# A change to a kernel

A Trainium2 kernel in Tile. Each change is traced through the code before it is run; then its result is given, and at the end why.

## The inputs

From the reference program:

~~~python
kernel_name = 'mk_conv_preact_d2_conv_nhwc192_62bd21'
~~~

The reference program's inputs, by name, type and shape:

~~~text
x: float32 [8, 56, 56, 192]
L0_conv_p_w: float32 [576, 192]
L0_conv_p_b: float32 [576]
L0_conv_q_w: float32 [576, 192]
L0_conv_q_b: float32 [576]
L0_conv_v_w: float32 [576, 192]
L0_conv_v_b: float32 [576]
L0_conv_o_w: float32 [192, 576]
L0_conv_o_b: float32 [192]
L0_conv_slope: float32 [1, 576]
L0_conv_t1_w0: float32 [32, 1]
L0_conv_t1_b0: float32 [32]
L0_conv_t1_ws: float32 [3, 32, 32]
L0_conv_t1_bs: float32 [3, 32]
L0_conv_t1_wo: float32 [576, 32]
L0_conv_t1_bo: float32 [576]
L0_conv_t2_w0: float32 [32, 1]
L0_conv_t2_b0: float32 [32]
L0_conv_t2_ws: float32 [3, 32, 32]
L0_conv_t2_bs: float32 [3, 32]
L0_conv_t2_wo: float32 [576, 32]
L0_conv_t2_bo: float32 [576]
L1_conv_W_in: float32 [768, 192]
L1_conv_conv_w: float32 [384, 1, 3, 3]
L1_conv_conv_b: float32 [384]
L1_conv_x_proj_weight: float32 [8, 44, 384]
L1_conv_dt_projs_weight: float32 [8, 384, 12]
L1_conv_dt_projs_bias: float32 [8, 384]
L1_conv_A_logs: float32 [3072, 16]
L1_conv_Ds: float32 [3072]
L1_conv_ln_w: float32 [384]
L1_conv_ln_b: float32 [384]
L1_conv_W_out: float32 [192, 384]
~~~

## The kernel

This version passes the check below. Lines that stand in the diff are not repeated here, as marked.

~~~python
from contextlib import ExitStack
import numpy as np
import concourse.bacc as bacc
import concourse.bass as bass
import concourse.tile as tile
from concourse import mybir
from concourse._compat import with_exitstack
from concourse.bass_utils import run_bass_kernel_spmd
from concourse.masks import make_identity
F32 = mybir.dt.float32
AF = mybir.ActivationFunctionType
ALU = mybir.AluOpType
PSUM = bass.MemoryType.PSUM
DRAM = bass.MemoryType.DRAM
HW = 56
L = HW * HW
C = 192
CP = 96
NT = 7
T = L // NT
RT = T // HW
D1 = 576
DC = 72
NCH = D1 // DC
LAGS = 2 * HW - 1
RPE = 32
LAMBDA = 0.95
DI = 384
# ... lines 29 to 48 stand in the diff
    nc = tc.nc
    B = out.shape[0]
    const = ctx.enter_context(tc.tile_pool(name="const", bufs=1))
    small = ctx.enter_context(tc.tile_pool(name="small", bufs=2))
    dram = ctx.enter_context(tc.tile_pool(name="dram", bufs=1, space=DRAM))
    def load(name, pool=const):
        t = pool.tile(list(a[name].shape), F32, name=name, tag=name)
        nc.sync.dma_start(t, a[name])
        return t
    ident = const.tile([128, 128], F32, name="ident")
    make_identity(nc, ident)
    gmat = load("gmat")
    eps = const.tile([128, 1], F32, name="eps")
    nc.vector.memset(eps, 1e-5)
    gstat = const.tile([CP, B, 2, 2], F32, name="gstat")
    x1d = [dram.tile([CP, 2, L], F32, name=f"x1d{b}") for b in range(B)]
    def group_stats(src, mean, rstd, ps_pool, tag):
        st = small.tile([CP, 2, NT, 6], F32, name="gst")
        mv = small.tile([CP, 2, 2], F32, name="gmv")
        for c in range(2):
            for t in range(NT):
                nc.vector.bn_stats(st[:, c, t, :], src[:, c, t * T : (t + 1) * T])
            nc.vector.bn_aggr(mv[:, c, :], st[:, c])
        pm = ps_pool.tile([CP, 2], F32, name="pm", tag=tag)
        nc.tensor.matmul(pm, gmat, mv[:, :, 0], start=True, stop=True)
        nc.vector.tensor_copy(mean, pm)
        dv = small.tile([CP, 2], F32, name="gdv")
        nc.vector.tensor_sub(dv, mv[:, :, 0], mean)
        nc.vector.tensor_mul(dv, dv, dv)
        nc.vector.tensor_add(dv, dv, mv[:, :, 1])
        pv = ps_pool.tile([CP, 2], F32, name="pv", tag=tag)
        nc.tensor.matmul(pv, gmat, dv, start=True, stop=True)
        sd = small.tile([CP, 2], F32, name="gsd")
        nc.scalar.activation(sd, pv, AF.Sqrt, bias=eps[:CP])
        nc.vector.reciprocal(rstd, sd)
    with ExitStack() as l0:
        w0 = l0.enter_context(tc.tile_pool(name="w0", bufs=1))
        big = l0.enter_context(tc.tile_pool(name="big", bufs=1))
        two = l0.enter_context(tc.tile_pool(name="two", bufs=2))
        ps = l0.enter_context(tc.tile_pool(name="ps", bufs=2, space=PSUM))
        po_pool = l0.enter_context(tc.tile_pool(name="po", bufs=1, space=PSUM))
        wq, wv, wp, wo = (load(n, w0) for n in ("q_wT", "v_wT", "p_wT", "o_wT"))
        qb, vb, pb = (load(n, w0) for n in ("q_b", "v_b", "p_b"))
        ob = load("o_b", w0)
        ad = dram.tile([2, D1, LAGS], F32, name="ad")
        td = dram.tile([2, HW, D1, HW], F32, name="td")
        with tc.tile_pool(name="rpe", bufs=1) as rp:
            lags = load("lags", rp)
            sl = load("slope", rp)
            nc.vector.tensor_scalar(sl, sl, 0.0, 1.0, ALU.max, ALU.min)
            nc.vector.tensor_scalar(sl, sl, 1.0 - LAMBDA, LAMBDA, ALU.mult, ALU.add)
            zero = rp.tile([DC, HW - 1], F32, name="zero")
            nc.vector.memset(zero, 0.0)
            decay = rp.tile([DC, NCH, LAGS], F32, name="decay")
            nc.vector.memset(decay[:, :, HW - 1 : HW], 1.0)
            for ch in range(NCH):
                nc.vector.tensor_tensor_scan(
                    decay[:, ch, HW:],
                    sl[:, ch : ch + 1].to_broadcast([DC, HW - 1]),
                    zero,
                    1.0,
                    ALU.mult,
                    ALU.add,
                )
                nc.vector.tensor_copy(decay[:, ch, HW - 2 :: -1], decay[:, ch, HW:])
            for ax, t in enumerate(("t1", "t2")):
                m = {n: load(f"{t}_{n}", rp) for n in ("w0", "b0", "ws", "bs", "wo", "bo")}
                r = rp.tile([RPE, LAGS], F32, name="r0", bufs=2)
                nc.scalar.activation(r, lags, AF.Relu, bias=m["b0"], scale=m["w0"])
                for i in range(3):
                    pr = ps.tile([RPE, LAGS], F32, name="pr", tag="proj")
                    nc.tensor.matmul(pr, m["ws"][:, i, :], r, start=True, stop=True)
                    r = rp.tile([RPE, LAGS], F32, name="r0", bufs=2)
                    nc.scalar.activation(r, pr, AF.Relu, bias=m["bs"][:, i : i + 1])
                am = rp.tile([DC, NCH, LAGS], F32, name="am", bufs=2)
                for ch in range(NCH):
                    pa = ps.tile([DC, LAGS], F32, name="pa", tag="proj")
                    nc.tensor.matmul(
                        pa, m["wo"][:, ch * DC : (ch + 1) * DC], r, start=True, stop=True
                    )
                    nc.vector.scalar_tensor_tensor(
                        am[:, ch, :], pa, m["bo"][:, ch : ch + 1], decay[:, ch, :], ALU.add, ALU.mult
                    )
                nc.sync.dma_start(ad[ax].rearrange("(c p) l -> p c l", p=DC), am)
                for j in range(HW):
                    eng = nc.sync if j % 2 else nc.scalar
                    eng.dma_start(td[ax, j], ad[ax, :, HW - 1 - j : LAGS - j])
        lh = [big.tile([120, DC, HW], F32, name=f"lh{i}") for i in range(2)]
        rh = [big.tile([120, DC, HW], F32, name=f"rh{i}") for i in range(2)]
        for t in lh + rh:
            nc.gpsimd.memset(t[32:64], 0.0)
        for b in range(B):
            acc = big.tile([CP, 2, L], F32, name="acc")
            for c in range(2):
                nc.sync.dma_start(acc[:, c, :], a["x"][b, c])
            mean = small.tile([CP, 2], F32, name="mean0")
            rstd = small.tile([CP, 2], F32, name="rstd0")
            group_stats(acc, mean, rstd, ps, "proj")
            xn = big.tile([CP, 2, L], F32, name="xn")
            for c in range(2):
                nc.vector.tensor_scalar(
                    xn[:, c], acc[:, c], mean[:, c : c + 1], rstd[:, c : c + 1], ALU.subtract, ALU.mult
                )
                nc.vector.tensor_scalar(acc[:, c], acc[:, c], ob[:, c : c + 1], None, ALU.add)
            def project(w, bias, ch, t, name):
                pp = ps.tile([DC, T], F32, name="pp", tag="proj")
                for c in range(2):
                    nc.tensor.matmul(
                        pp,
                        w[:, c, ch * DC : (ch + 1) * DC],
                        xn[:, c, t * T : (t + 1) * T],
                        start=(c == 0),
                        stop=(c == 1),
                    )
                s = two.tile([DC, T], F32, name=name)
                nc.scalar.activation(s, pp, AF.Silu, bias=bias[:, ch : ch + 1])
                return s
            for ch in range(NCH):
                lt, rt = lh[ch % 2], rh[ch % 2]
                nc.sync.dma_start(lt[0:HW], td[0, :, ch * DC : (ch + 1) * DC, :])
                nc.sync.dma_start(rt[64 : 64 + HW], td[1, :, ch * DC : (ch + 1) * DC, :])
                qv = two.tile([DC, L], F32, name="qv")
                for t in range(NT):
                    q = project(wq, qb, ch, t, "q")
                    v = project(wv, vb, ch, t, "v")
                    nc.vector.tensor_mul(qv[:, t * T : (t + 1) * T], q, v)
                for g in range(8):
                    pt = ps.tile([HW, 7, DC], F32, name="pt", tag="turn")
                    for i in range(7):
                        h = g * 7 + i
                        nc.tensor.transpose(
                            pt[:, i, :], qv[:, h * HW : (h + 1) * HW], ident[:DC, :DC]
                        )
                    nc.scalar.copy(
                        rt[0:HW, :, g * 7 : g * 7 + 7], pt.rearrange("p h d -> p d h")
                    )
                for g in range(8):
                    pt = ps.tile([HW, 7, DC], F32, name="pt", tag="turn")
                    for i in range(7):
                        nc.tensor.transpose(pt[:, i, :], qv[:, g * 7 + i :: HW], ident[:DC, :DC])
                    nc.vector.tensor_copy(
                        lt[64 : 64 + HW, :, g * 7 : g * 7 + 7], pt.rearrange("p w d -> p d w")
                    )
                o = big.tile([HW, DC, HW], F32, name="o")
                for g in range(DC // 9):
                    pz = ps.tile([HW, 9, HW], F32, name="pz", tag="toep")
                    for i in range(9):
                        d = g * 9 + i
                        nc.tensor.matmul(pz[:, i, :], lt[:, d, :], rt[:, d, :], start=True, stop=True)
                    if g % 2:
                        nc.vector.tensor_copy(o[:, g * 9 : g * 9 + 9, :], pz)
                    else:
                        nc.scalar.copy(o[:, g * 9 : g * 9 + 9, :], pz)
                for t in range(NT):
                    p = project(wp, pb, ch, t, "p")
                    pt = ps.tile([DC, T], F32, name="pt", tag="turn")
                    for i in range(RT):
                        nc.tensor.transpose(
                            pt[:, i * HW : (i + 1) * HW], o[:, :, t * RT + i], ident[:HW, :HW]
                        )
                    g = two.tile([DC, T], F32, name="g")
                    nc.vector.tensor_mul(g, p, pt)
                    po = po_pool.tile([CP, 2, 512], F32, name="po")
                    for c in range(2):
                        nc.tensor.matmul(
                            po[:, c, :T], wo[:, ch, c * CP : (c + 1) * CP], g, start=True, stop=True
                        )
                    sl_ = slice(t * T, (t + 1) * T)
                    nc.vector.tensor_add(acc[:, :, sl_], acc[:, :, sl_], po[:, :, :T])
# ... lines 218 to 232 stand in the diff
    nc.vector.tensor_scalar(anf, anf, -1.0, None, ALU.mult)
    ds = load("Ds", w1)
    dsum = w1.tile([128, NB], F32, name="dsum")
# ... lines 236 to 445 stand in the diff
    def split(v, p):
        v = np.asarray(v, np.float32)
        return t(np.swapaxes(v.reshape(-1, p, *v.shape[1:]), 0, 1))
    a = {}
    x = np.asarray(i["x"], np.float32)
    a["x"] = t(x.reshape(x.shape[0], L, 2, CP).transpose(0, 2, 3, 1))
    for n in "qvp":
        a[f"{n}_wT"] = split(np.asarray(i[f"L0_conv_{n}_w"]).T, CP)
        a[f"{n}_b"] = split(i[f"L0_conv_{n}_b"], DC)
    a["o_wT"] = split(np.asarray(i["L0_conv_o_w"]).T, DC)
    a["o_b"] = split(i["L0_conv_o_b"], CP)
    a["slope"] = split(np.asarray(i["L0_conv_slope"])[0], DC)
    for n in ("t1", "t2"):
        p = f"L0_conv_{n}_"
        a[f"{n}_w0"] = t(i[p + "w0"])
        a[f"{n}_b0"] = t(np.asarray(i[p + "b0"])[:, None])
        a[f"{n}_ws"] = t(np.asarray(i[p + "ws"]).transpose(2, 0, 1))
        a[f"{n}_bs"] = t(np.asarray(i[p + "bs"]).T)
        a[f"{n}_wo"] = t(np.asarray(i[p + "wo"]).T)
        a[f"{n}_bo"] = split(i[p + "bo"], DC)
    p = "L1_conv_"
    a["W_inT"] = split(np.asarray(i[p + "W_in"]).T, CP)
    a["conv_w"] = split(np.asarray(i[p + "conv_w"]).reshape(DI, 9), 128)
    for n in ("conv_b", "ln_w", "ln_b"):
        a[n] = split(i[p + n], 128)
# ... lines 471 to 479 stand in the diff
    a["Ds"] = t(np.asarray(i[p + "Ds"]).reshape(K, NB, 128).transpose(2, 0, 1))
    a["W_outT"] = split(np.asarray(i[p + "W_out"]).T, 128)
    a["gmat"] = np.kron(np.eye(CP // 6), np.full((6, 6), 1 / 6)).astype(np.float32)
    lag = np.arange(1 - HW, HW, dtype=np.float32)
    a["lags"] = t(np.broadcast_to(np.where(lag < 0, -HW - lag, lag), (RPE, LAGS)))
    return a
def kernel(**inputs):
    arrays = _laid_out(inputs)
    nc = bacc.Bacc("TRN2", target_bir_lowering=False, num_devices=1)
    aps = {
        n: nc.dram_tensor(f"in_{n}", v.shape, F32, kind="ExternalInput").ap() for n, v in arrays.items()
    }
    B = arrays["x"].shape[0]
    out = nc.dram_tensor("out_y", (B, 2, CP, L), F32, kind="ExternalOutput").ap()
    with tile.TileContext(nc) as tc:
        conv_kernel(tc, aps, out)
    r = run_bass_kernel_spmd(nc, [{f"in_{n}": v for n, v in arrays.items()}], core_ids=[0])
    y = np.asarray(r.results[0]["out_y"])
    return np.ascontiguousarray(y.transpose(0, 3, 1, 2)).reshape(B, HW, HW, C)
~~~

## The check

Each version is built for the chip and then run in the instruction-level simulator with its race detector on. The run must end, and the outputs must be finite and agree with the reference within bounds. A version can fail by a data race, a semaphore race, a deadlock, NaN or inf, wrong values, a read of memory that it has not written, or a refusal by the build. The simulator fills memory that was never written with NaN and refuses most reads of bytes that still belong to an earlier tile. Tile gives a tile its slot at its first write; tiles of one tag take their slots in the order in which the code first writes them, while other ready work may be reordered; a deadlock over slots is found when the kernel is built.

## Change 1, to the kernel above

~~~diff
--- before.py
+++ after.py
@@ -29,20 +29,20 @@
 NB = DI // 128
 K = 8
 N = 16
+HN = N // 2
 R = 12
-NC = 8
-LC = L // NC
-RC = LC // HW
 XR = 64
+W = 127
+NG = -(-L // (4 * W))
 DIRS = {
-    0: (False, 1, False),
-    4: (False, 1, True),
-    3: (False, 0, False),
-    7: (False, 0, True),
-    1: (True, 1, False),
-    6: (True, 1, False),
-    5: (True, 1, True),
-    2: (True, 1, True),
+    0: (0, False, 0),
+    4: (0, True, 2),
+    3: (1, False, 0),
+    7: (1, True, 2),
+    1: (2, False, 0),
+    6: (2, False, 1),
+    5: (2, True, 1),
+    2: (2, True, 2),
 }
 @with_exitstack
 def conv_kernel(ctx: ExitStack, tc: tile.TileContext, a: dict, out: bass.AP):
@@ -218,15 +218,9 @@
             group_stats(acc, gstat[:, b, :, 0], gstat[:, b, :, 1], ps, "proj")
             nc.sync.dma_start(x1d[b], acc)
     w1 = ctx.enter_context(tc.tile_pool(name="w1", bufs=1))
-    img = ctx.enter_context(tc.tile_pool(name="img", bufs=1))
-    scr = ctx.enter_context(tc.tile_pool(name="scr", bufs=1))
-    pre = ctx.enter_context(tc.tile_pool(name="pre", bufs=2))
-    wk = ctx.enter_context(tc.tile_pool(name="wk", bufs=3))
-    bcd = ctx.enter_context(tc.tile_pool(name="bcd", bufs=3, space=DRAM))
-    py = ctx.enter_context(tc.tile_pool(name="py", bufs=2, space=PSUM))
-    pm = ctx.enter_context(tc.tile_pool(name="pm", bufs=2, space=PSUM))
-    win, xpw, wout = load("W_inT", w1), load("x_proj", w1), load("W_outT", w1)
-    cw, cb, lnw, lnb = (load(n, w1) for n in ("conv_w", "conv_b", "ln_w", "ln_b"))
+    xpw = load("x_proj", w1)
+    cw, cb, lnw, lnb, pxb = (load(n, w1) for n in ("conv_w", "conv_b", "ln_w", "ln_b", "px_bias"))
+    diag = load("diag", w1)
     an = load("A_logs", w1)
     anf = an.rearrange("p k d n -> p (k d n)")
     nc.scalar.activation(anf, anf, AF.Exp)
@@ -236,210 +230,400 @@
     nc.vector.tensor_reduce(
         dsum, ds.rearrange("p k d -> p d k"), mybir.AxisListType.X, ALU.add
     )
-    ones = w1.tile([128, 128], F32, name="ones")
-    nc.vector.memset(ones, 1.0 / DI)
-    dts = [w1.tile([R + 1, LC], F32, name=f"dts{i}") for i in range(2)]
-    for t in dts:
-        nc.gpsimd.memset(t, 1.0)
-    def lines(t, c0, cols, flip, n_lines, parity):
-        i0 = c0 + (parity - c0) % 2
-        n = (c0 + n_lines - i0 + 1) // 2
-        v = t.rearrange("p d (h w) -> p d h w", w=HW)
-        if cols:
-            v = v.rearrange("p d h w -> p d w h")
-        v = v[:, :, i0 : i0 + 2 * n - 1 : 2, :]
-        return v[:, :, :, ::-1] if flip else v
+    xod = [[dram.tile([128, NB, L], F32, name=f"xo{b}_{o}") for o in range(3)] for b in range(B)]
+    yod = [[dram.tile([128, NB, L], F32, name=f"yo{b}_{o}") for o in range(3)] for b in range(B)]
+    def halves(t):
+        return t.rearrange("p d (h w) -> p d h w", w=HW)
     for b in range(B):
-        def normed(t):
-            x1 = pre.tile([CP, 2, T], F32, name="x1", tag="xs")
+        def normed(pool, t):
+            x1 = pool.tile([CP, 2, T], F32, name="x1")
             nc.sync.dma_start(x1, x1d[b][:, :, t * T : (t + 1) * T])
-            xn = pre.tile([CP, 2, T], F32, name="x1n", tag="du")
+            xn = pool.tile([CP, 2, T], F32, name="x1n")
             for c in range(2):
                 nc.vector.tensor_scalar(
                     xn[:, c], x1[:, c], gstat[:, b, c, 0:1], gstat[:, b, c, 1:2], ALU.subtract, ALU.mult
                 )
             return x1, xn
-        xc = img.tile([128, NB, L], F32, name="xc")
-        for d in range(NB):
-            xp = scr.tile([128, HW + 2, HW + 2], F32, name="xp", tag="scr")
-            for edge in (xp[:, 0, :], xp[:, HW + 1, :], xp[:, :, 0], xp[:, :, HW + 1]):
-                nc.gpsimd.memset(edge, 0.0)
+        with ExitStack() as st:
+            one = st.enter_context(tc.tile_pool(name="prep1", bufs=1))
+            pre = st.enter_context(tc.tile_pool(name="prep", bufs=2))
+            pm = st.enter_context(tc.tile_pool(name="pp", bufs=4, space=PSUM))
+            win = one.tile([CP, 2, 2 * DI], F32, name="win")
+            nc.sync.dma_start(win, a["W_inT"])
+            xp = [one.tile([128, HW + 2, HW + 2], F32, name=f"xp{d}") for d in range(NB)]
+            dg = one.tile([128, NB, 9, 128], F32, name="dg")
+            for d in range(NB):
+                for edge in (xp[d][:, 0, :], xp[d][:, HW + 1, :], xp[d][:, :, 0], xp[d][:, :, HW + 1]):
+                    nc.gpsimd.memset(edge, 0.0)
+                for j in range(9):
+                    nc.vector.tensor_scalar(
+                        dg[:, d, j, :], ident, cw[:, d, j : j + 1], None, ALU.mult
+                    )
             for t in range(NT):
-                _, xn = normed(t)
-                pp = pm.tile([128, T], F32, name="pp", tag="pm")
+                _, xn = normed(pre, t)
+                for d in range(NB):
+                    pp = pm.tile([128, T], F32, name="pp")
+                    for c in range(2):
+                        nc.tensor.matmul(
+                            pp, win[:, c, d * 128 : (d + 1) * 128], xn[:, c], start=(c == 0), stop=(c == 1)
+                        )
+                    nc.scalar.copy(
+                        xp[d][:, 1 + t * RT : 1 + (t + 1) * RT, 1 : HW + 1],
+                        pp.rearrange("p (h w) -> p h w", w=HW),
+                    )
+            xc = one.tile([128, NB, L], F32, name="xc")
+            xcv = xc.rearrange("p d (h w) -> p d h w", w=HW)
+            for t in range(NT):
+                for d in range(NB):
+                    pc = pm.tile([128, RT, HW], F32, name="pc", tag="pp")
+                    for j in range(9):
+                        dy, dx = divmod(j, 3)
+                        nc.tensor.matmul(
+                            pc,
+                            dg[:, d, j, :],
+                            xp[d][:, t * RT + dy : t * RT + dy + RT, dx : dx + HW],
+                            start=(j == 0),
+                            stop=(j == 8),
+                        )
+                    nc.scalar.activation(
+                        xc[:, d, t * T : (t + 1) * T],
+                        pc.rearrange("p h w -> p (h w)"),
+                        AF.Silu,
+                        bias=cb[:, d : d + 1],
+                    )
+                for o in range(2):
+                    xo = pre.tile([128, NB, T], F32, name=f"xo{o}")
+                    for par in range(2):
+                        src = xcv[:, :, t * RT + par : (t + 1) * RT : 2, :]
+                        dst = halves(xo)[:, :, par::2, :]
+                        if par != o:
+                            src = src[:, :, :, ::-1]
+                        if o:
+                            nc.gpsimd.tensor_copy(dst, src)
+                        else:
+                            nc.vector.tensor_copy(dst, src)
+                    nc.sync.dma_start(xod[b][o][:, :, t * T : (t + 1) * T], xo)
+            xct = xcv.rearrange("p d h w -> p d w h")
+            for t in range(NT):
+                xo = pre.tile([128, NB, T], F32, name="xo2", tag="xo0")
+                for par in range(2):
+                    src = xct[:, :, t * RT + par : (t + 1) * RT : 2, :]
+                    dst = halves(xo)[:, :, par::2, :]
+                    if par:
+                        nc.gpsimd.tensor_copy(dst, src[:, :, :, ::-1])
+                    else:
+                        nc.vector.tensor_copy(dst, src)
+                nc.sync.dma_start(xod[b][2][:, :, t * T : (t + 1) * T], xo)
+        with ExitStack() as st:
+            one = st.enter_context(tc.tile_pool(name="scan1", bufs=1))
+            pre = st.enter_context(tc.tile_pool(name="front", bufs=2))
+            one_ = st.enter_context(tc.tile_pool(name="front1", bufs=1))
+            blk = st.enter_context(tc.tile_pool(name="blk", bufs=4))
+            hp = st.enter_context(tc.tile_pool(name="hp", bufs=5))
+            cbp = st.enter_context(tc.tile_pool(name="cbp", bufs=2))
+            cdp = st.enter_context(tc.tile_pool(name="cdp", bufs=3, space=DRAM))
+            pb = st.enter_context(tc.tile_pool(name="pb", bufs=3, space=PSUM))
+            pmisc = st.enter_context(tc.tile_pool(name="pmisc", bufs=1, space=PSUM))
+            pyp = st.enter_context(tc.tile_pool(name="pyp", bufs=1, space=PSUM))
+            ysn = one.tile([128, NB, L], F32, name="ysn")
+            das = [one.tile([128, 2, HN, W + 1], F32, name=f"da{i}") for i in range(3)]
+            for t in das:
+                nc.gpsimd.memset(t[:, :, :, 0], 0.0)
+            yp2 = [pyp.tile([128, 2, 256], F32, name="yps")]
+            n_da = 0
+            def front(k, g):
+                o, rev, _ = DIRS[k]
+                nch = 4 if g < L // (4 * W) else 1
+                u0 = g * 4 * W
+                n = nch * W
+                m = min(n, L - u0)
+                p0 = L - u0 - m if rev else u0
+                f = {"nch": nch, "m": m, "u0": u0, "p0": p0}
+                xs = pre.tile([128, NB, 4 * W], F32, name="xs")
+                lo = n - m if rev else 0
+                if m < n:
+                    z = slice(0, n - m) if rev else slice(m, n)
+                    nc.gpsimd.memset(xs[:, :, z], 0.0)
+                nc.sync.dma_start(xs[:, :, lo : lo + m], xod[b][o][:, :, p0 : p0 + m])
+                f["xs"] = xs
+                def turned(v):
+                    return v[..., ::-1] if rev else v
+                px = pmisc.tile([XR, 512], F32, name="px", tag="misc")
+                for d in range(NB):
+                    nc.tensor.matmul(
+                        px[:, :n], xpw[:, d, k, :], xs[:, d, :n], start=(d == 0), stop=(d == NB - 1)
+                    )
+                pxs = pre.tile([XR, 4 * W], F32, name="pxs")
+                nc.scalar.activation(pxs[:, :n], turned(px[:, :n]), AF.Identity, bias=pxb)
+                yield f
+                dtw = f_dtw[k]
+                delta = pre.tile([128, NB, 4 * W], F32, name="delta")
+                for d in range(NB):
+                    pd = pmisc.tile([128, 512], F32, name="pd", tag="misc")
+                    nc.tensor.matmul(
+                        pd[:, :n], dtw[:, d * 128 : (d + 1) * 128], pxs[0 : R + 1, :n], start=True, stop=True
+                    )
+                    nc.scalar.activation(delta[:, d, :n], pd[:, :n], AF.Softplus)
+                f["delta"] = delta
+                yield f
+                cd = cdp.tile([2, N, 2 * W], F32, name="cd")
+                ns = (nch + 1) // 2
+                w2 = n // ns
+                f["cb"] = []
+                for s in range(ns):
+                    nc.sync.dma_start(cd[s, :, :w2], pxs[48 : 48 + N, s * w2 : (s + 1) * w2])
+                def broadcast(s):
+                    cbt = cbp.tile([128, N, 2 * W], F32, name="cbt")
+                    nc.sync.dma_start(
+                        cbt[:, :, :w2],
+                        cd[s : s + 1, :, :w2].to_broadcast([128, N, w2]),
+                    )
+                    f["cb"].append(cbt)
+                broadcast(0)
+                yield f
+                du = one_.tile([128, NB, 4 * W], F32, name="du")
+                nc.vector.tensor_mul(du[:, :, :n], delta[:, :, :n], turned(xs[:, :, :n]))
+                f["dut"], f["bd"] = [], []
+                for c in range(nch):
+                    pt = pmisc.tile([W, 512], F32, name="pt", tag="misc")
+                    for d in range(NB):
+                        nc.tensor.transpose(
+                            pt[:, d * 128 : (d + 1) * 128], du[:, d, c * W : (c + 1) * W], ident
+                        )
+                    nc.tensor.transpose(
+                        pt[:, DI : DI + XR], pxs[:, c * W : (c + 1) * W], ident[:XR, :XR]
+                    )
+                    dut = blk.tile([W, DI + N], F32, name="dut")
+                    nc.scalar.copy(dut[:, :DI], pt[:, :DI])
+                    nc.scalar.copy(dut[:, DI:], pt[:, DI + 32 : DI + 32 + N])
+                    bd = blk.tile([W, N, 64], F32, name="bd")
+                    nc.vector.tensor_tensor(
+                        bd,
+                        diag[:W].rearrange("p (o j) -> p o j", o=1).to_broadcast([W, N, 64]),
+                        dut[:, DI:].rearrange("p (n o) -> p n o", o=1).to_broadcast([W, N, 64]),
+                        ALU.mult,
+                    )
+                    f["dut"].append(dut)
+                    f["bd"].append(bd)
+                    yield f
+                if ns > 1:
+                    broadcast(1)
+                    yield f
+            def sums(job):
+                k, f, d, s, w, hs, yp = job
+                o, rev, place = DIRS[k]
+                ncs = w // W
+                for half in range(2):
+                    for n in range(HN):
+                        nc.tensor.matmul(
+                            yp[:, :w],
+                            ident,
+                            hs[half][:, :ncs, n, 1:],
+                            start=(half == 0 and n == 0),
+                            stop=(half == 1 and n == HN - 1),
+                        )
+                v0 = s * 2 * W
+                m = min(w, f["m"] - v0)
+                p0 = f["p0"] + (f["m"] - v0 - m if rev else v0)
+                src = yp[:, :m]
+                if rev:
+                    src = src[:, ::-1]
+                dst = ysn[:, d, p0 : p0 + m]
+                if k == 0:
+                    nc.vector.scalar_tensor_tensor(
+                        dst, f["xs"][:, d, v0 : v0 + m], dsum[:, d : d + 1], src, ALU.mult, ALU.add
+                    )
+                elif place == 0:
+                    nc.scalar.copy(dst, src)
+                elif place == 1:
+                    nc.vector.tensor_add(dst, dst, src)
+                else:
+                    if d == 0:
+                        f["yo"] = one.tile([128, NB, 2 * W], F32, name="yo")
+                    yo = f["yo"]
+                    nc.vector.tensor_add(yo[:, d, :m], dst, src)
+                    if d == NB - 1:
+                        nc.sync.dma_start(yod[b][o][:, :, p0 : p0 + m], yo[:, :, :m])
+            f_dtw = {}
+            def get_dtw(k):
+                t = pre.tile([R + 1, DI], F32, name="dtw")
+                nc.sync.dma_start(t, a["dt_w"][:, k, :])
+                f_dtw[k] = t
+            stream = [(k, g) for k in DIRS for g in range(NG)]
+            get_dtw(0)
+            gen = front(*stream[0])
+            for f in gen:
+                pass
+            pending = []
+            n_job = 0
+            for i, (k, g) in enumerate(stream):
+                nxt = None
+                nf = None
+                if i + 1 < len(stream):
+                    if stream[i + 1][1] == 0:
+                        get_dtw(stream[i + 1][0])
+                    nxt = front(*stream[i + 1])
+                if g == 0:
+                    carry = one.tile([128, NB, N], F32, name="carry", bufs=2)
+                    nc.gpsimd.memset(carry, 0.0)
+                nch = f["nch"]
+                ns = (nch + 1) // 2
+                for s in range(ns):
+                    ncs = nch // ns
+                    w = ncs * W
+                    for d in range(NB):
+                        hs, dts = [], []
+                        for half in range(2):
+                            da = das[n_da % 3]
+                            n_da += 1
+                            for n in range(HN):
+                                src = f["delta"][:, d, s * 2 * W : s * 2 * W + w]
+                                nc.scalar.activation(
+                                    da[:, :ncs, n, 1:],
+                                    src.rearrange("p (c t) -> p c t", t=W),
+                                    AF.Exp,
+                                    scale=an[:, k, d, half * HN + n : half * HN + n + 1],
+                                )
+                            dts.append(da)
+                            hs.append(hp.tile([128, 2, HN, W + 1], F32, name="h"))
+                        for c in range(ncs):
+                            dut, bd = f["dut"][2 * s + c], f["bd"][2 * s + c]
+                            for half in range(2):
+                                bx = pb.tile([128, HN, W + 1], F32, name="bx")
+                                prev = (
+                                    hs[half][:, c - 1, :, W]
+                                    if c
+                                    else carry[:, d, half * HN : half * HN + HN]
+                                )
+                                nc.scalar.copy(bx[:, :, 0], prev)
+                                for r in range(2):
+                                    rows = slice(64 * r, min(64 * r + 64, W))
+                                    nr = rows.stop - rows.start
+                                    for q in range(2):
+                                        n0 = half * HN + 4 * q
+                                        nc.tensor.matmul(
+                                            bx[:, 4 * q : 4 * q + 4, 1 + 64 * r : 1 + 64 * r + nr],
+                                            dut[rows, d * 128 : (d + 1) * 128],
+                                            bd[rows, n0 : n0 + 4, :nr],
+                                            start=True,
+                                            stop=True,
+                                        )
+                                nc.vector.tensor_tensor_scan(
+                                    hs[half][:, c].rearrange("p n t -> p (n t)"),
+                                    dts[half][:, c].rearrange("p n t -> p (n t)"),
+                                    bx.rearrange("p n t -> p (n t)"),
+                                    0.0,
+                                    ALU.mult,
+                                    ALU.add,
+                                )
+                        for half in range(2):
+                            h = hs[half]
+                            if g < NG - 1:
+                                nc.scalar.copy(
+                                    carry[:, d, half * HN : half * HN + HN], h[:, ncs - 1, :, W]
+                                )
+                            nc.gpsimd.tensor_tensor(
+                                h[:, :ncs, :, 1:],
+                                h[:, :ncs, :, 1:],
+                                f["cb"][s][:, half * HN : half * HN + HN, :w].rearrange(
+                                    "p n (c t) -> p c n t", t=W
+                                ),
+                                ALU.mult,
+                            )
+                        pending.append((k, f, d, s, w, hs, yp2[0][:, n_job % 2, :]))
+                        n_job += 1
+                        if len(pending) > 1:
+                            sums(pending.pop(0))
+                        if nxt is not None:
+                            nf = next(nxt, nf)
+                if nxt is not None:
+                    for nf in nxt:
+                        pass
+                f = nf
+            while pending:
+                sums(pending.pop(0))
+        with ExitStack() as st:
+            one = st.enter_context(tc.tile_pool(name="ln1", bufs=1))
+            wk = st.enter_context(tc.tile_pool(name="ln", bufs=2))
+            pm = st.enter_context(tc.tile_pool(name="lnp", bufs=2, space=PSUM))
+            py = st.enter_context(tc.tile_pool(name="lny", bufs=1, space=PSUM))
+            win = one.tile([CP, 2, 2 * DI], F32, name="win")
+            nc.sync.dma_start(win, a["W_inT"])
+            wout = one.tile([128, NB, C], F32, name="wout")
+            nc.sync.dma_start(wout, a["W_outT"])
+            ones = one.tile([128, 128], F32, name="ones")
+            nc.vector.memset(ones, 1.0 / DI)
+            yc2 = one.tile([128, NB, L], F32, name="y2")
+            nc.sync.dma_start(yc2, yod[b][2])
+            y2 = yc2.rearrange("p d (w h) -> p d w h", h=HW)
+            for t in range(NT):
+                pos = slice(t * T, (t + 1) * T)
+                x1, xn = normed(wk, t)
+                ya = wk.tile([128, NB, T], F32, name="ya")
+                yb = wk.tile([128, NB, T], F32, name="yb")
+                nc.sync.dma_start(ya, yod[b][0][:, :, pos])
+                nc.sync.dma_start(yb, yod[b][1][:, :, pos])
+                y = wk.tile([128, NB, T], F32, name="y")
+                for par in range(2):
+                    va, vb = (halves(v)[:, :, par::2, :] for v in (ya, yb))
+                    if par:
+                        va = va[:, :, :, ::-1]
+                    else:
+                        vb = vb[:, :, :, ::-1]
+                    nc.vector.tensor_add(halves(y)[:, :, par::2, :], va, vb)
+                for par in range(2):
+                    vy = halves(y)[:, :, :, par::2]
+                    rows = slice(t * RT, (t + 1) * RT)
+                    if par:
+                        hi = HW - 1 - t * RT
+                        v = y2[:, :, 1::2, hi - RT + 1 : hi + 1][:, :, :, ::-1]
+                    else:
+                        v = y2[:, :, 0::2, rows]
+                    nc.vector.tensor_add(vy, vy, v.rearrange("p d w h -> p d h w"))
+                p1 = pm.tile([128, T], F32, name="p1", tag="pm")
+                for d in range(NB):
+                    nc.tensor.matmul(p1, ones, y[:, d], start=(d == 0), stop=(d == NB - 1))
+                yc = wk.tile([128, NB, T], F32, name="yc")
+                for d in range(NB):
+                    nc.vector.tensor_sub(yc[:, d], y[:, d], p1)
+                sq = wk.tile([128, NB, T], F32, name="sq")
+                nc.scalar.activation(sq, yc, AF.Square)
+                p2 = pm.tile([128, T], F32, name="p2", tag="pm")
+                for d in range(NB):
+                    nc.tensor.matmul(p2, ones, sq[:, d], start=(d == 0), stop=(d == NB - 1))
+                rs = wk.tile([128, T], F32, name="rs")
+                nc.scalar.activation(rs, p2, AF.Sqrt, bias=eps)
+                nc.vector.reciprocal(rs, rs)
+                pz = py.tile([128, NB, 512], F32, name="pz")
+                for d in range(NB):
+                    for c in range(2):
+                        nc.tensor.matmul(
+                            pz[:, d, :T],
+                            win[:, c, DI + d * 128 : DI + (d + 1) * 128],
+                            xn[:, c],
+                            start=(c == 0),
+                            stop=(c == 1),
+                        )
+                sz = wk.tile([128, NB, T], F32, name="sz", tag="sq")
+                nc.scalar.activation(sz, pz[:, :, :T], AF.Silu)
+                for d in range(NB):
+                    nc.vector.tensor_mul(yc[:, d], yc[:, d], rs)
+                    nc.vector.tensor_scalar(
+                        yc[:, d], yc[:, d], lnw[:, d : d + 1], lnb[:, d : d + 1], ALU.mult, ALU.add
+                    )
+                nc.vector.tensor_mul(yc, yc, sz)
+                po = py.tile([128, 2, 512], F32, name="po")
                 for c in range(2):
-                    nc.tensor.matmul(
-                        pp, win[:, c, d * 128 : (d + 1) * 128], xn[:, c], start=(c == 0), stop=(c == 1)
-                    )
-                nc.scalar.copy(
-                    xp[:, 1 + t * RT : 1 + (t + 1) * RT, 1 : HW + 1],
-                    pp.rearrange("p (h w) -> p h w", w=HW),
-                )
-            dg = scr.tile([128, 9, 128], F32, name="dg")
-            for j in range(9):
-                nc.vector.tensor_scalar(dg[:, j, :], ident, cw[:, d, j : j + 1], None, ALU.mult)
-            for t in range(NT):
-                pc = pm.tile([128, RT, HW], F32, name="pc", tag="pm")
-                for j in range(9):
-                    dy, dx = divmod(j, 3)
-                    nc.tensor.matmul(
-                        pc,
-                        dg[:, j, :],
-                        xp[:, t * RT + dy : t * RT + dy + RT, dx : dx + HW],
-                        start=(j == 0),
-                        stop=(j == 8),
-                    )
-                nc.scalar.activation(
-                    xc[:, d, t * T : (t + 1) * T],
-                    pc.rearrange("p h w -> p (h w)"),
-                    AF.Silu,
-                    bias=cb[:, d : d + 1],
-                )
-        y = img.tile([128, NB, L], F32, name="y")
-        for d in range(NB):
-            nc.scalar.activation(y[:, d], xc[:, d], AF.Copy, scale=dsum[:, d : d + 1])
-        pending = None
-        def drain():
-            nonlocal pending
-            if pending is None:
-                return
-            yp, k, c0 = pending
-            cols, back, _ = DIRS[k]
-            for parity in range(2):
-                dst = lines(y, c0, cols, parity == back, RC, parity)
-                i0 = (parity - c0) % 2
-                src = yp[:, :, :LC].rearrange("p d (l w) -> p d l w", w=HW)[:, :, i0::2, :]
-                nc.vector.tensor_add(dst, dst, src)
-            pending = None
-        step = 0
-        for k, (cols, back, rev) in DIRS.items():
-            dtw = pre.tile([R + 1, DI], F32, name="dtw")
-            nc.sync.dma_start(dtw, a["dt_w"][:, k, :])
-            carry = pre.tile([128, N, NB], F32, name="carry")
-            order = list(range(NC))
-            if rev:
-                order.reverse()
-            for nth, ci in enumerate(order):
-                c0 = ci * RC
-                xs = pre.tile([128, NB, LC], F32, name="xs")
-                xsl = xs.rearrange("p d (l w) -> p d l w", w=HW)
-                for parity in range(2):
-                    i0 = (parity - c0) % 2
-                    nc.gpsimd.tensor_copy(
-                        xsl[:, :, i0::2, :], lines(xc, c0, cols, parity == back, RC, parity)
-                    )
-                px = pm.tile([XR, LC], F32, name="px", tag="pm")
-                for d in range(NB):
-                    nc.tensor.matmul(
-                        px, xpw[:, d, k, :], xs[:, d], start=(d == 0), stop=(d == NB - 1)
-                    )
-                bcs = pre.tile([2 * N, LC], F32, name="bcs")
-                nc.scalar.copy(bcs, px[32 : 32 + 2 * N])
-                bc_dram = bcd.tile([2 * N, LC], F32, name="bc_dram")
-                nc.sync.dma_start(bc_dram, bcs)
-                dt = dts[step % 2]
-                step += 1
-                nc.scalar.copy(dt[0:R], px[0:R])
-                tmp = scr.tile([128, 3, NB, LC], F32, name="tmp", tag="scr")
-                e, u, ln = tmp[:, 0], tmp[:, 1], tmp[:, 2]
-                delta = pre.tile([128, NB, LC], F32, name="delta")
-                du = pre.tile([128, NB, LC], F32, name="du")
-                for d in range(NB):
-                    pd = pm.tile([128, LC], F32, name="pd", tag="pm")
-                    nc.tensor.matmul(
-                        pd, dtw[:, d * 128 : (d + 1) * 128], dt, start=True, stop=True
-                    )
-                    nc.scalar.activation(e[:, d], pd, AF.Abs)
-                    nc.scalar.activation(delta[:, d], pd, AF.Relu)
-                nc.scalar.activation(e, e, AF.Exp, scale=-1.0)
-                nc.scalar.activation(ln, e, AF.Ln, bias=1.0)
-                nc.scalar.activation(u, e, AF.Copy, bias=1.0)
-                nc.vector.scalar_tensor_tensor(u, u, 1.0, e, ALU.subtract, ALU.subtract)
-                nc.vector.tensor_sub(ln, ln, u)
-                nc.vector.tensor_add(delta, delta, ln)
-                nc.vector.tensor_mul(du, delta, xs)
-                yp = py.tile([128, NB, 512], F32, name="yp")
-                for n in range(N):
-                    if n % 2 == 0:
-                        bc = wk.tile([128, 2, 2, LC], F32, name="bc")
-                        nc.sync.dma_start(
-                            bc.rearrange("p a c l -> p (a c l)"),
-                            bc_dram[2 * n : 2 * n + 4, :]
-                            .rearrange("(o r) l -> o (r l)", o=1)
-                            .to_broadcast([128, 4 * LC]),
-                        )
-                    bn, cn = (
-                        bc[:, n % 2, j : j + 1, :].to_broadcast([128, NB, LC]) for j in range(2)
-                    )
-                    da = wk.tile([128, NB, LC], F32, name="da")
-                    h = wk.tile([128, NB, LC], F32, name="h")
-                    for d in range(NB):
-                        nc.scalar.activation(da[:, d], delta[:, d], AF.Exp, scale=an[:, k, d, n : n + 1])
-                    nc.vector.tensor_tensor(h, du, bn, ALU.mult)
-                    for d in range(NB):
-                        hd, dd = h[:, d], da[:, d]
-                        if rev:
-                            hd, dd = hd[:, ::-1], dd[:, ::-1]
-                        first = carry[:, n, d : d + 1] if nth else 0.0
-                        nc.vector.tensor_tensor_scan(hd, dd, hd, first, ALU.mult, ALU.add)
-                    if nth < NC - 1:
-                        nc.gpsimd.tensor_copy(carry[:, n, :], h[:, :, 0 if rev else LC - 1])
-                    nc.vector.tensor_tensor(h, h, cn, ALU.mult)
                     for d in range(NB):
                         nc.tensor.matmul(
-                            yp[:, d, :LC], ident, h[:, d], start=(n == 0), stop=(n == N - 1)
-                        )
-                    if n == 1:
-                        drain()
-                pending = (yp, k, c0)
-        drain()
-        for t in range(NT):
-            pos = slice(t * T, (t + 1) * T)
-            x1, xn = normed(t)
-            p1 = pm.tile([128, T], F32, name="p1", tag="pm")
-            for d in range(NB):
-                nc.tensor.matmul(p1, ones, y[:, d, pos], start=(d == 0), stop=(d == NB - 1))
-            yc = wk.tile([128, NB, T], F32, name="yc", tag="h")
-            for d in range(NB):
-                nc.vector.tensor_sub(yc[:, d], y[:, d, pos], p1)
-            sq = wk.tile([128, NB, T], F32, name="sq", tag="da")
-            nc.scalar.activation(sq, yc, AF.Square)
-            p2 = pm.tile([128, T], F32, name="p2", tag="pm")
-            for d in range(NB):
-                nc.tensor.matmul(p2, ones, sq[:, d], start=(d == 0), stop=(d == NB - 1))
-            rs = wk.tile([128, T], F32, name="rs", tag="bc")
-            nc.scalar.activation(rs, p2, AF.Sqrt, bias=eps)
-            nc.vector.reciprocal(rs, rs)
-            pz = py.tile([128, NB, 512], F32, name="pz", tag="yp")
-            for d in range(NB):
-                for c in range(2):
-                    nc.tensor.matmul(
-                        pz[:, d, :T],
-                        win[:, c, DI + d * 128 : DI + (d + 1) * 128],
-                        xn[:, c],
-                        start=(c == 0),
-                        stop=(c == 1),
-                    )
-            sz = wk.tile([128, NB, T], F32, name="sz", tag="da")
-            nc.scalar.activation(sz, pz[:, :, :T], AF.Silu)
-            for d in range(NB):
-                nc.vector.tensor_mul(yc[:, d], yc[:, d], rs)
-                nc.vector.tensor_scalar(
-                    yc[:, d], yc[:, d], lnw[:, d : d + 1], lnb[:, d : d + 1], ALU.mult, ALU.add
-                )
-            nc.vector.tensor_mul(yc, yc, sz)
-            po = py.tile([128, NB, 512], F32, name="po", tag="yp")
-            for c in range(2):
-                for d in range(NB):
-                    nc.tensor.matmul(
-                        po[:CP, c, :T],
-                        wout[:, d, c * CP : (c + 1) * CP],
-                        yc[:, d],
-                        start=(d == 0),
-                        stop=(d == NB - 1),
-                    )
-            nc.vector.tensor_add(x1, x1, po[:CP, 0:2, :T])
-            nc.sync.dma_start(out[b].rearrange("c p l -> p c l")[:, :, pos], x1)
+                            po[:CP, c, :T],
+                            wout[:, d, c * CP : (c + 1) * CP],
+                            yc[:, d],
+                            start=(d == 0),
+                            stop=(d == NB - 1),
+                        )
+                nc.vector.tensor_add(x1, x1, po[:CP, 0:2, :T])
+                nc.sync.dma_start(out[b].rearrange("c p l -> p c l")[:, :, pos], x1)
 def _laid_out(i):
     def t(v):
         return np.ascontiguousarray(np.asarray(v, np.float32))
@@ -471,9 +655,11 @@
     xw = np.asarray(i[p + "x_proj_weight"], np.float32)
     padded = np.zeros((K, XR, DI), np.float32)
     padded[:, :R] = xw[:, :R]
-    padded[:, 32::2] = xw[:, R : R + N]
-    padded[:, 33::2] = xw[:, R + N :]
+    padded[:, 32 : 32 + N] = xw[:, R : R + N]
+    padded[:, 48 : 48 + N] = xw[:, R + N :]
     a["x_proj"] = t(padded.reshape(K, XR, NB, 128).transpose(3, 2, 0, 1))
+    a["px_bias"] = t((np.arange(XR) == R)[:, None])
+    a["diag"] = t(np.arange(128)[:, None] % 64 == np.arange(64))
     dw = np.asarray(i[p + "dt_projs_weight"], np.float32).transpose(2, 0, 1)
     a["dt_w"] = t(np.concatenate([dw, np.asarray(i[p + "dt_projs_bias"], np.float32)[None]], 0))
     a["A_logs"] = t(np.asarray(i[p + "A_logs"]).reshape(K, NB, 128, N).transpose(2, 0, 1, 3))
~~~

### Trace

1. Hunks in order.
 - Constants: `HN`=8, `W`=127, `NG`=ceil(3136/508)=7. `DIRS` becomes (order, rev, place).
 - Pools and loads: the long-lived second-layer pools go. `px_bias` [64,1] and `diag` [128,64] are loaded into `w1`.
 - Prep phase: `xp0..2`, `dg`, `xc`, PSUM tag `pp` ×4, and DRAM images `xod`.
 - Scan phase: `front`, `sums`, `das`, `h` ×5, `bx` ×3, one `misc` bank, one `yps` bank, and DRAM `cd`/`yod`.
 - Norm phase: reads `yod`, with tags `pm`, `pz` and `po`.
 - Host: B goes to rows 32..47 and C to 48..63, plus two new arrays.

2. PSUM. Prep takes 4 banks. In the scan phase, `bx` [128,8,128] fp32 is 4096 B, two banks, so 3×2=6. `misc` is 1 and `yps` [128,2,256] is 1, giving exactly 8. The norm phase takes 2 + 3 (`pz`) + 2 (`po`) = 7. The `ps` and `po` pools of the first layer closed with `l0`. It fits.

3. SBUF in the scan phase, bytes per partition padded to 32.
 - `scan1`: 37632 + 3·8192 + 2·192 + 3072 = 65664.
 - `front`: 2·(6112+2048+6112+1536) = 31616. `du`: 6112.
 - `blk`: 4·(1600+4096) = 22784. `hp`: 40960. `cbp`: 32512. Subtotal 199648.
 - `w1`: 6144+128+96+32+256+1536+96+32 = 8320. `small`: about 1024. `const`: about 960 for small B.
 - Total about 210000 against about 208 KiB, about 3 KB spare. Prep is near 145 KB.

4. Group arithmetic. g=0..5: nch=4, n=m=508. g=6: u0=3048, nch=1, n=127, m=88. For rev, p0=0 and lo=39; columns 0..38 are zeroed and 39..126 loaded, so turning the strip puts data first. For non-rev, 88..126 are zeroed. Every byte of `xs[:, :, :n]` is written. The padding contributes du=0, and `if g < NG - 1` keeps its state out of `carry`.

5. Front data. Row 12 of `padded` is zero and the bias adds 1, so `pxs[0 : R + 1]` ends in the ones row for `dt_w`. The transposes fill 384+64=448 columns of `pt`; B sits at `DI + 32`. `cd` is written for `:w2` (254, or 127 at g=6) and read back over the same range.

6. Scan. `das` column 0 is zero, memset once, and the Exp writes `1:` only. At each n the state is therefore 0·state + `bx[:, n, 0]`, the copied `prev`. Matmuls fill columns 1..64 (r=0) and 65..127 (r=1, nr=63), so nothing is unwritten. `diag` is p%64==j, so column 64r+j receives du·B at time 64r+j. Only one scan tensor, `bx`, lies in PSUM. Does start=True erase the copied column 0? The Trainium skill's PSUM page says only bits are cleared, not data. The column survives.

7. Can the two row tiles collide? r=0 contracts rows 0..63 and r=1 rows 64..126, and both write each bank of `bx`. The skill's PSUM page says different row tiles may not access one bank at the same time. Issue order is r0q0 (bank 0), r0q1 (bank 1), r1q0 (bank 0), r1q1 (bank 1). Adjacent instructions from different row tiles hit different banks: r1q0 may run beside r0q1, on bank 1 versus bank 0. r0q0 shares a row tile with r0q1, which streams after it, and the skill's TensorE page says matmuls start and end in program order. So r1q0, starting after r0q1 starts, follows the whole streaming of r0q0. r1q1 likewise follows r1q0, which ends after r0q1. There is no semaphore here, but the q-inner loop separates the users of a bank. This is not proved for the drain tail, so some risk stays.

8. `yps` shares one bank between two halves. `sums` emits all 16 matmuls and the read of one job before the next job's start. Bank-level tracking orders that reader before the next group, and no two groups are open together. Quiet.

9. Slots.
 - `h`: job j+1 holds two beside job j's two; `sums(j)` is emitted before job j+2 writes. Five suffice.
 - `dut`: the fourth `next` comes after s=1,d=0, when `dut[0]` and `dut[1]` of the old group have their last readers emitted; dut2 of the next group comes after s=1,d=2.
 - `cbt`: `broadcast(0)` follows the third job, the last reader of `cb[0]`; `broadcast(1)` follows all six jobs.
 - `xs`: group i+2 writes only after `sums` of the last job of group i, since `sums(pending.pop(0))` precedes `next`.
 - After g=6 (three jobs) `for nf in nxt` finishes the front.
 Every awaited release belongs to code emitted earlier, so no cycle appears.

10. `carry` is read as `prev` at c=0, rewritten after each s from `h[:, ncs - 1, :, W]`, and that copy precedes the in-place GpSimd multiply. GpSimd touches `h` and `cbt` only, both SBUF.

11. Orders. Old `back`=1 flipped odd lines, and o=0 flips par=1. Old `back`=0 flipped even lines, and o=1 flips par=0. o=2 flips odd columns. RT=8 is even, so local parity equals global. All `rev` flags match the old table. Place 0 writes, 1 adds, 2 adds and stores: o=0 by 0,4; o=1 by 3,7; o=2 by 1,6,5,2. In rev, s=0 lands at p0+254 and s=1 at p0, with `src[:, ::-1]`. The skip term `dsum` enters once, at k=0.

12. Norm. At t=0 odd columns read h indices 48..55 reversed, at t=6 0..7 reversed, which undoes the column flip. `ya` flips odd rows and `yb` even ones. `xp` borders are memset and interiors filled over 7 strips before the convolution reads them.

13. Legality. `AF.Softplus` replaces an Abs/Exp/Ln chain, and the skill does not say whether it is in a set. The matmul in `sums` writes [128,w] from a [128,ncs,127] operand; counts agree at 254 and 127. `v[..., ::-1]` is a new indexing form. No printed line refuses these.

14. Forecast: no certain fault. The riskiest access is the pair of row-tile writes into one `bx` bank, closed by the order `for r in range(2)` outside `for q in range(2)`. Behind it stand Softplus and the 3 KB space margin. A pass is expected.

Verdict before the run: it passes the check (chance of passing: 68 in 100).

### Result

The version failed with a data race.

~~~text
PsumBankConflict: PSUM bank conflict (core 0): PE WRITE(bx_30624) and the earlier PE WRITE(bx_30624) both use PSUM bank 0, partitions 0-31, and nothing orders them: the earlier instruction is PE instruction #19244 and engine PE is only synchronized with PE instructions through #19243. PSUM collision: two Tensor Engine matmuls from different row tiles (stationary operands at SBUF partitions 0 and 64, tiling mode 64x128) write the same PSUM bank quadrant (partitions 0-127 and 0-127) without ordering. The PE array runs different row tiles of one tiling mode concurrently; on trn2 this is NRT error 1004 (PSUM_COLLISION) at 4 or more fp32 columns per matmul and silently wrong sums at 1-2 columns.
Prior Instruction I-30626 :  PE Matmult wait:S[DVE_49]>=2583 out=[dt.float32@bx_30624_set+1:[[1024, 128], [128, 4], [1, 64]]] in=[dt.float32@bd_30570_set:[[1024, 64], [1, 256]], dt.float32@dut_30567_set:[[400, 64], [1, 128]]] start_tensor_calc=True stop_tensor_calc=True tile_size=(64, 128) tile_position=(0, 0) 
Current Instruction I-30628 :  PE Matmult out=[dt.float32@bx_30624_set+65:[[1024, 128], [128, 4], [1, 63]]] in=[dt.float32@bd_30570_set+65536:[[1024, 63], [64, 4], [1, 63]], dt.float32@dut_30567_set+25600:[[400, 63], [1, 128]]] start_tensor_calc=True stop_tensor_calc=True tile_size=(64, 128) tile_position=(64, 0) 
~~~

## Trying a fix

The message names two matmuls of one `bx` tile: I-30626, stationary at partition 0, output from column 1, and I-30628, partition 64, output from column 65. These are r=0, q=0 and r=1, q=0; both write bank 0. I-30628 has no wait, and PE is synchronized only through #19243, while the earlier write is #19244. Step 7 names this pair but relies on the intervening q=1 matmul; queue order does not order row tiles. The split `rows = slice(64 * r, min(64 * r + 64, W))` set it off, and q=1 repeats it in the other bank. A repair can supply a completed wait between the row tiles. The carry copy touches both banks from ScalarE, so moving it between them supplies that wait without another tile or instruction.

~~~diff
--- before.py
+++ after.py
@@ -496,6 +496,7 @@
                                     else carry[:, d, half * HN : half * HN + HN]
                                 )
-                                nc.scalar.copy(bx[:, :, 0], prev)
                                 for r in range(2):
+                                    if r:
+                                        nc.scalar.copy(bx[:, :, 0], prev)
                                     rows = slice(64 * r, min(64 * r + 64, W))
                                     nr = rows.stop - rows.start
~~~

Tile orders accesses of two engines to one bank, so the copy waits for both r=0 matmuls and the r=1 matmuls wait for the copy, in both banks. Column 0 is still filled before the scan, and start=True clears bits only. Buffers and space do not change. The risks are that the tracker sees no overlap between column 0 and the matmul columns, or that a numerical fault was hidden behind the race. Chance of passing: 80 in 100.

The patched version passed the check.

The pass confirms that the moved copy leaves no race that the detector reports, with outputs inside the bounds; the patched version was not run on a chip. This cures the fault. It gives up overlap between the r=0 and r=1 matmuls of a tile, also where they write different banks, and the copy now waits for both r=0 matmuls. No other printed matmul slices its contraction to start above partition 0.

## Why change 1 failed

The rule that decides the case comes from the Trainium skill's PSUM page: different row tiles may not access one PSUM bank at the same time, and software must order them. Before the change no printed matmul contracted a partition range starting above 0, so no second row tile existed.

A chip is exposed too: that page reports error 1004 measured for writes from different row tiles of one tiling mode into one bank and quadrant at four or more columns.

The trace in hindsight. Step 7 found the right pair and closed it wrongly. It quoted the rule, then claimed that r1q0, "starting after r0q1 starts, follows the whole streaming of r0q0" and that "the q-inner loop separates the users of a bank".

Two things were assumed. One intervening matmul was taken as ordering, and the end of streaming was taken as the end of PSUM writes. The Trainium skill's TensorE page says columns still drain for about 128 cycles after the last one enters, and that different row tiles start about 4 ns apart. Start and end in program order still permits overlap.

Step 7 itself admitted the drain tail was "not proved", yet step 14 named the loop order as the closing line. The printed `rows` slice, the shared `bx[:, 4 * q : 4 * q + 4, ...]` and the lack of any wait were enough to forecast a data race.

Two slips did not bear on the result. Step 6's "column 64r+j" of `bx` is column 1+64r+j, since the slice starts at `1 + 64 * r`. Step 10's "`h` and `cbt` only" leaves out the GpSimd memsets of `das`, `carry` and `xs`, which are in SBUF too. The PSUM totals of step 2 recount correctly, and the space total of step 3 to within about 100 bytes. The row slices and the q-inner loop stand in the patched version; the carry copy between the two values of r now supplies the order that the loop did not.

To carry over. When a change slices a contraction into partition ranges that start in different row tiles, check that no two of those matmuls from different row tiles of one tiling mode write the same PSUM bank and quadrant without a wait or an explicit drain between them; disjoint columns or a matmul between them do not order them.
